# A change to a kernel

A Trainium2 kernel in Tile. Each change is traced through the code before it is run; then its result is given, and at the end why.

## The inputs

From the reference program:

~~~python
kernel_name = 'mk_gps_d2_gnn_r8_7d0531'
~~~

The reference program's inputs, by name, type and shape:

~~~text
x: float32 [6250, 256]
src: int32 [100000]
dst: int32 [100000]
edge_attr_128: float32 [100000, 128]
edge_weight: float32 [100000]
node_vec1: float32 [6250, 1]
node_vec1_n2: float32 [6250, 1]
L0_gnn_c1_w1: float32 [256, 256]
L0_gnn_c1_b1: float32 [256]
L0_gnn_c1_w2: float32 [256, 256]
L0_gnn_c1_b2: float32 [256]
L0_gnn_c1_g: float32 [256]
L0_gnn_c1_b: float32 [256]
L0_gnn_bn1_g: float32 [256]
L0_gnn_bn1_b: float32 [256]
L0_gnn_c2_w1: float32 [256, 256]
L0_gnn_c2_b1: float32 [256]
L0_gnn_c2_w2: float32 [256, 256]
L0_gnn_c2_b2: float32 [256]
L0_gnn_c2_g: float32 [256]
L0_gnn_c2_b: float32 [256]
L0_gnn_bn2_g: float32 [256]
L0_gnn_bn2_b: float32 [256]
L0_mix_kln_weight: float32 [8, 1, 32]
L0_mix_kln_bias: float32 [8, 1, 32]
L0_mix_vln_weight: float32 [8, 1, 32]
L0_mix_vln_bias: float32 [8, 1, 32]
L0_ffn_gamma: float32 [256]
L0_ffn_beta: float32 [256]
L0_ffn_Wr: float32 [256, 8]
L0_ffn_br: float32 [8]
L0_ffn_W1: float32 [8, 256, 512]
L0_ffn_b1: float32 [8, 512]
L0_ffn_W2: float32 [8, 512, 256]
L0_ffn_b2: float32 [8, 256]
L1_gnn_z_in: float32 [512, 256]
L1_gnn_z_out: float32 [512, 256]
L1_gnn_W_cent: float32 [1, 256]
L1_gnn_b_cent: float32 [256]
L1_gnn_W_vor: float32 [1, 256]
L1_gnn_b_vor: float32 [256]
L1_gnn_W_sum: float32 [128, 256]
L1_gnn_b_sum: float32 [256]
L1_mix_W_qkv: float32 [256, 384]
L1_mix_W_out: float32 [128, 256]
L1_mix_b_out: float32 [256]
L1_ffn_W_gat: float32 [256, 16]
L1_ffn_att_src: float32 [4, 4]
L1_ffn_att_dst: float32 [4, 4]
L1_ffn_b_gat: float32 [16]
L1_ffn_ln_gamma: float32 [16]
L1_ffn_ln_beta: float32 [16]
L1_ffn_W1: float32 [4, 256, 512]
L1_ffn_b1: float32 [4, 512]
L1_ffn_W2: float32 [4, 512, 256]
L1_ffn_b2: float32 [4, 256]
L1_ffn_edge_index: int32 [2, 131072]
~~~

## The kernel

This version passes the check below. Parts that the changes do not touch are left out, as marked.

~~~python
from contextlib import ExitStack
import concourse.bass as bass
import concourse.tile as tile
from concourse import mybir
from concourse.masks import make_identity
BF16 = mybir.dt.bfloat16
F32 = mybir.dt.float32
I32 = mybir.dt.int32
AF = mybir.ActivationFunctionType
OP = mybir.AluOpType
AX = mybir.AxisListType
PSUM = bass.MemoryType.PSUM
DRAM = bass.MemoryType.DRAM
DVE = mybir.EngineType.DVE
P = 128
N = 6250
NT = 49
NP = NT * P
LAST = N - (NT - 1) * P
C = 256
E1 = 100000
W1C = 782
E2 = 131072
W2C = E2 // P
SLOTS = W1C + NT - 1
SG = -(-SLOTS // P)
EDGE_BITS, EDGE_ONE = 17, 1 << 30
NODE_BITS, NODE_ONE = 13, 1 << 26
EPS = 1e-5
BIG = 3.0e38
FAR = 1.5e38
SHORT, SHORT_CH = 800, 80
LONG_CH = 64
OUT_OF_LIST = 1 << 20
Q = 4
GE = 4
NG = -(-W1C // GE)
RING = 15
AHEAD = 8
NP_MASK = 8191
class Net:
    def __init__(self, ctx, tc, a, out):
        self.ctx, self.tc, self.nc, self.a, self.out = ctx, tc, tc.nc, a, out
        self.const = ctx.enter_context(tc.tile_pool(name="const", bufs=1))
        self.dram = ctx.enter_context(tc.tile_pool(name="dram", bufs=1, space=DRAM))
        self.scat = 0
        self.behind = None
    def psum(self, mm, es):
        self.banks = {"mm": mm, "es": es, "kv": 1, "numbers": 1}
        return self.tc.tile_pool(name="ps", bufs=1, space=PSUM)
    def mm(self, name="mm"):
        return self.ps.tile([P, 512], F32, tag=name, name=name, bufs=self.banks[name])
    def tr(self):
        return self.mm()
    def back(self):
        return self.ps.tile([P, 2, 512], F32, tag="back", name="back", bufs=1)
    def bcast(self, src, n):
        return bass.AP(tensor=src.tensor, offset=src.offset, ap=[[0, P], [1, n]])
    def vec(self, pool, name, n=C):
        t = pool.tile([P, n], F32, name=f"v_{name}")
        self.nc.sync.dma_start(t, self.bcast(self.a[name], n))
        return t
    def row(self, pool, name, n=C):
        t = pool.tile([1, n], F32, name=f"r_{name}")
        self.nc.sync.dma_start(t, bass.AP(tensor=self.a[name].tensor, offset=self.a[name].offset, ap=[[n, 1], [1, n]]))
        return t
    def col(self, pool, name):
        t = pool.tile([P, 2], F32, name=f"c_{name}")
        self.nc.sync.dma_start(t, self.a[name].rearrange("(j p) -> p j", p=P))
        return t
# ... lines 71 to 98 left out
    def transpose2(self, dst, src):
# ... lines 100 to 103 left out
        nc.scalar.copy(dst, pt[:, :C].rearrange("p (j r) -> p j r", j=2))
# ... lines 105 to 109 left out
    def layernorm(self, pool, dst, src):
# ... lines 111 to 116 left out
        nc.vector.tensor_scalar(dst, src, mv[:, 0:1], r, op0=OP.subtract, op1=OP.mult)
    def dense(self, ps, xT, w, bias=None, rows=P):
        nc = self.nc
        if bias is not None:
            nc.tensor.matmul(ps, lhsT=self.ones[0:1, :rows], rhs=bias, start=True, stop=False)
        for j in range(2):
            nc.tensor.matmul(ps, lhsT=xT[:, j, :], rhs=w[:, j, :], start=(bias is None and j == 0), stop=(j == 1))
    def step(self, us):
# ... lines 125 to 131 left out
    def after_this(self, *works):
        self.ahead = 0.0
        def chain():
            for w in works:
                yield from w
        self.behind = chain()
# ... lines 138 to 142 left out
    def bitonic(self, x, y, out):
# ... lines 144 to 148 left out
        def plain(src, dst, d):
            (a, b), (lo, hi) = halves(src, d), halves(dst, d)
            nc.vector.tensor_tensor(lo, a, b, op=OP.min)
            nc.vector.tensor_tensor(hi, a, b, op=OP.max)
        def turned(src, dst, d):
            v = src.rearrange("p (n b h d) -> p n b h d", b=2, h=2, d=d)
            w = dst.rearrange("p (n b h d) -> p n b h d", b=2, h=2, d=d)
# ... lines 156 to 159 left out
        def across(src, dst):
# ... lines 161 to 163 left out
            for i in range(2):
                nc.scalar.copy(dst[:, i * 512:(i + 1) * 512], ps[:, i, :])
# ... lines 166 to 220 left out
    def list_of(self, dst, flat, extra):
# ... lines 222 to 224 left out
        nc.sync.dma_start(dst[0:P - 1, 0:w], bass.AP(tensor=flat.tensor, offset=flat.offset,
                                                     ap=[[W1C, P - 1], [1, w]]))
        nc.sync.dma_start(dst[P - 1:P, 0:tail], flat[(P - 1) * W1C:E1].rearrange("(p w) -> p w", p=1))
    def keyed_by(self, node, x, y):
# ... lines 229 to 234 left out
        nc.vector.memset(xi[:, W1C:W2C], (((NP - 1) << EDGE_BITS) | EDGE_ONE))
# ... lines 236 to 238 left out
    def ordered(self):
        nc, tc = self.nc, self.tc
        self.by_dst = self.dram.tile([SG * P, P], I32, name="by_dst")
        self.by_dst_w = self.dram.tile([SG * P, P], F32, name="by_dst_w")
        flat, flat_w = (t.rearrange("r e -> (r e)") for t in (self.by_dst, self.by_dst_w))
        with tc.tile_pool(name="ordered", bufs=1, side="right") as sp:
            d = sp.tile([P, W1C + 1], I32, name="d")
            nc.vector.memset(d[96:P, :], 1 << 20)
            self.list_of(d, self.a["dst"], 1)
# ... lines 248 to 259 left out
            nc.vector.tensor_reduce(falls, fall, axis=AX.X, op=OP.max)
# ... lines 261 to 275 left out
            unsorted = nc.values_load(flag[0:1, 0:1], min_val=0, max_val=1)
            with tc.If(unsorted > 0):
                with tc.tile_pool(name="unsorted", bufs=1, side="right") as up:
                    x = up.tile([P, W2C], F32, name="ux")
                    y = up.tile([P, W2C], F32, name="uy")
# ... lines 281 to 285 left out
                    num = up.tile([P, W2C], I32, name="unum")
                    nc.vector.tensor_scalar(num, xi, (1 << EDGE_BITS) - 1, None, op0=OP.bitwise_and)
                    nc.vector.tensor_scalar(num, num, E1 - 1, None, op0=OP.min)
                    us = up.tile([P, W2C], I32, name="us")
                    uw = up.tile([P, W2C], F32, name="uw")
                    for c in range(W2C):
                        for dst, name in ((us, "src"), (uw, "edge_weight")):
                            self.gather(dst[:, c:c + 1], self.a[name].rearrange("(e o) -> e o", o=1), num[:, c:c + 1])
# ... lines 294 to 297 left out
                    full = SG * P * P // W2C
                    nc.sync.dma_start(flat.rearrange("(p w) -> p w", w=W2C), us[0:full, :])
                    nc.sync.dma_start(flat_w.rearrange("(p w) -> p w", w=W2C), uw[0:full, :])
    def slots(self, sp, keys, bits):
        nc = self.nc
        last = sp.tile([P, SG], I32, name="last", tag="last")
        nc.sync.dma_start(last, keys[0:SG * P, P - 1:P].rearrange("(g p) o -> p (g o)", p=P))
        nc.vector.tensor_scalar(last, last, bits + 7, 63, op0=OP.logical_shift_right, op1=OP.bitwise_and)
        lf = sp.tile([P, SG], F32, name="lf", tag="lf")
        nc.vector.tensor_copy(lf, last)
# ... lines 308 to 327 left out
        nc.vector.tensor_reduce(tile_of, ge, axis=AX.X, op=OP.add)
        nc.vector.tensor_scalar(tile_of, tile_of, -1.0, None, op0=OP.add)
        at = sp.tile([P, SG], I32, name="at", tag="at")
        nc.vector.tensor_sub(at, num, tile_of)
        nc.vector.tensor_scalar(tile_of, tile_of, float(P), None, op0=OP.mult)
# ... lines 333 to 344 left out
    def slot_rows(self, sp, keys, at, tile_of, g, bits, top, outs):
# ... lines 346 to 355 left out
        for i, dst in enumerate(outs):
            nc.tensor.transpose(pt[:, i * P:(i + 1) * P], lowf[:, i, :], self.ident)
            nc.vector.tensor_copy(dst[:, g * P:(g + 1) * P], pt[:, i * P:(i + 1) * P])
    def groups(self, sp, keys, bits, top, outs, name):
# ... lines 360 to 372 left out
        nc.vector.tensor_reduce(most, far, axis=AX.X, op=OP.max)
# ... lines 374 to 393 left out
    def upright(self, src, dst):
        nc = self.nc
        for g0 in range(0, SG, 4):
# ... lines 397 to 400 left out
            w = min(n * P, dst.shape[1] - g0 * P)
            nc.vector.tensor_copy(dst[:, g0 * P:g0 * P + w], pt[:, 0:w])
    def dst_groups(self, pool):
# ... lines 404 to 407 left out
        with tc.tile_pool(name="dgroups", bufs=1) as sp:
            self.base1, self.wide1 = self.groups(sp, self.by_dst, NODE_BITS, N - 1, (self.src_of, self.node_of),
                                                 "dst")
# ... lines 411 to 413 left out
    def sort_src(self, pool):
        nc = self.nc
        self.by_src = self.dram.tile([E2 // P, P], I32, name="by_src")
        x = pool.tile([P, W2C], F32, name="sx")
        y = pool.tile([P, W2C], F32, name="sy")
# ... lines 419 to 427 left out
    def sort_gat(self, pool):
        nc = self.nc
        self.by_gat = self.dram.tile([P, W2C], I32, name="by_gat")
        ei = self.a["L1_ffn_edge_index"]
        x = pool.tile([P, W2C], F32, name="sx")
        y = pool.tile([P, W2C], F32, name="sy")
# ... lines 434 to 446 left out
    def src_groups(self):
        with self.tc.tile_pool(name="sgroups", bufs=1) as sp:
            self.base2, self.wide2 = self.groups(sp, self.by_src, EDGE_BITS, E1 - 1, (self.edge_of, self.from_of),
                                                 "src")
    def place(self, base, k):
        return self.nc.values_load(base[0:1, k:k + 1], engines=[DVE], min_val=0, max_val=NP - P,
                                   skip_runtime_bounds_check_because="clamped to the nodes on the chip")
    def window(self, acc, deg, base, k, ps, h):
        nc = self.nc
        r = self.place(base, k)
        if h:
            dst = acc[:, :, bass.ds(r, P)]
            nc.vector.tensor_tensor(dst, dst, ps[:, 0:h * P].rearrange("p (j n) -> p j n", j=h), op=OP.add)
        if deg is not None:
            d = deg[0:1, bass.ds(r, P)]
            nc.vector.tensor_tensor(d, d, ps[0:1, h * P:(h + 1) * P], op=OP.add)
    def edge_product(self, ps, rows, hot, deg, h, first, last):
        nc = self.nc
        for j in range(h):
            nc.tensor.matmul(ps[:, j * P:(j + 1) * P], lhsT=rows[:, j * P:(j + 1) * P], rhs=hot,
                             start=(first and j == 0), stop=(last and j == h - 1))
# ... lines 468 to 472 left out
    def mark(self, dst, node, w=None):
        if w is None:
            self.nc.vector.tensor_scalar(dst, self.numbers, node, None, op0=OP.is_equal)
        else:
            self.nc.vector.tensor_scalar(dst, self.numbers, node, w, op0=OP.is_equal, op1=OP.mult)
    def edge_pass(self, pool, acc, deg, table, idx, node, w, base, us):
# ... lines 479 to 485 left out
        for k in range(W1C + far):
            if k < W1C:
                self.gather(ring[k % RING], table, idx[:, k:k + 1])
# ... lines 489 to 496 left out
            if i >= 0:
                g = i // GE
                first, last = i % GE == 0, i % GE == GE - 1 or i == W1C - 1
                if first:
                    sums[g] = self.mm("es")
                self.edge_product(sums[g], ring[i % RING], hots[i % len(hots)], deg, h, first, last)
# ... lines 503 to 508 left out
    def edge_pass_if(self, wide, acc, deg, table, keys, bits, top, weights):
        nc, tc = self.nc, self.tc
        h = 0 if acc is None else acc.shape[1]
        flag = nc.values_load(wide[0:1, 0:1], min_val=0, max_val=1)
        with tc.If(flag > 0):
            with tc.tile_pool(name="slots", bufs=1, side="right") as sp:
# ... lines 515 to 519 left out
                idx = sp.tile([P, SG * P], I32, name="sidx")
                node = sp.tile([P, SG * P], F32, name="snode")
                w = None if weights is None else sp.tile([P, SG * P], F32, name="sw")
                for g in range(SG):
                    self.slot_rows(sp, keys, at, tile_of, g, bits, top, (idx, node))
                    if w is not None:
                        wr = sp.tile([P, P], F32, name="swrow", bufs=2)
                        self.gather(wr, weights, at[:, g:g + 1])
# ... lines 528 to 530 left out
                for k in range(SLOTS):
                    r = None
                    if h:
                        r = sp.tile([P, h * P], F32, name="sring", bufs=4)
                        self.gather(r, table, idx[:, k:k + 1])
# ... lines 536 to 545 left out
    def node_column(self, row, name, dst):
        nc = self.nc
        flat = self.dram.tile([NT, P], F32, name=f"flat_{name}")
        nc.sync.dma_start(flat.rearrange("(o t) p -> o (t p)", o=1), row)
        with self.tc.tile_pool(name="column", bufs=1, side="right") as sp:
# ... lines 551 to 554 left out
            nc.vector.tensor_copy(dst, pt[:, 0:NT])
    def gat_places(self, sp):
        nc = self.nc
        self.gfirst = self.const.tile([P, NT], I32, name="gfirst")
        self.glast = self.const.tile([P, NT], I32, name="glast")
        places = self.dram.tile([NP + 1, 1], F32, name="places")
# ... lines 561 to 571 left out
        junk = sp.tile([P, W2C], BF16, name="gjunk")
# ... lines 573 to 581 left out
        for t in range(NT + 2):
            if t < NT:
                r = sp.tile([P, W2C], F32, name="grow", bufs=3)
                self.gather(r.bitcast(I32), self.by_gat, run[:, t:t + 1])
                late.append(r)
            if t >= 2:
                nc.vector.tensor_scalar(junk, late[t - 2], least[:, t - 2:t - 1], None, op0=OP.is_lt, op1=OP.add,
                                        accum_out=inside[:, t - 2:t - 1])
            yield 1.7
        first = runs
        nc.vector.scalar_tensor_tensor(first, runs, float(W2C), inside, op0=OP.mult, op1=OP.add)
        total = sp.tile([1, 1], F32, name="gtotal")
        nc.vector.memset(total, float(E2))
        nc.sync.dma_start(places[0:NP, :].rearrange("(t p) o -> p (t o)", p=P), first)
        nc.sync.dma_start(places[NP:NP + 1, :], total)
        end = sp.tile([P, NT], F32, name="gend")
        nc.sync.dma_start(end, places[1:NP + 1, :].rearrange("(t p) o -> p (t o)", p=P))
        none = inside
        nc.vector.tensor_tensor(none, first, end, op=OP.is_equal)
        past = sp.tile([P, 1], F32, name="gpast")
        nc.vector.tensor_scalar(past, self.lane, LAST - 0.5, None, op0=OP.is_gt)
        nc.vector.tensor_tensor(none[:, NT - 1:NT], none[:, NT - 1:NT], past, op=OP.max)
        nc.vector.tensor_scalar(none, none, float(OUT_OF_LIST), None, op0=OP.mult)
        nc.vector.tensor_add(self.gfirst, first, none)
        nc.vector.scalar_tensor_tensor(self.glast, end, -1.0, none, op0=OP.add, op1=OP.add)
        yield 1.0
    def scatter(self, table, addr, w, row_of, limit):
        nc, tc = self.nc, self.tc
        key = f"scatter{self.scat}"
        self.scat += 1
        for c in range(w):
            i = nc.gpsimd.indirect_dma_start(
                out=table, out_offset=bass.IndirectOffsetOnAxis(ap=addr[:, c:c + 1], axis=0),
                in_=row_of(c), in_offset=None, bounds_check=limit - 1, oob_is_err=False)
            if c:
                tc.declare_no_dep(i.ins, group=key, reason="each edge has a row of its own")
            tc.add_to_no_dep_group(key, i.ins)
    def gather(self, dst, table, idx):
        self.nc.gpsimd.indirect_dma_start(
            out=dst, out_offset=None, in_=table, in_offset=bass.IndirectOffsetOnAxis(ap=idx, axis=0))
    def clear(self, table, pool, k, n, step):
        nc = self.nc
        t = pool.tile([P, step * n], F32, name="clear")
        nc.vector.memset(t, 0.0)
        view = table.rearrange("(p k) n -> p (k n)", p=P)
        for k0 in range(0, k, step):
            nc.scalar.dma_start(view[:, k0 * n:(k0 + step) * n], t)
    def load_x(self):
        nc = self.nc
        self.xa = self.const.tile([P, NT, C], F32, name="xa")
        nc.vector.memset(self.xa[:, NT - 1, :], 0.0)
        for t0 in range(0, NT - 1, 8):
            nc.sync.dma_start(self.xa[:, t0:t0 + 8, :],
                              self.a["x"][t0 * P:(t0 + 8) * P, :].rearrange("(t p) c -> p t c", p=P))
        nc.sync.dma_start(self.xa[0:LAST, NT - 1, :], self.a["x"][(NT - 1) * P:N, :])
    def hidden(self, pool, t, xt, w, b):
        nc = self.nc
        ph = self.mm()
        self.dense(ph[:, :C], xt, w)
        h = pool.tile([P, C], F32, name="h", bufs=3)
        nc.vector.tensor_add(h, ph[:, :C], b)
        nc.scalar.activation(h, h, AF.Relu)
        nc.sync.dma_start(self.table[t * P:(t + 1) * P, :], h)
    def first(self, pool):
        nc, tc = self.nc, self.tc
        self.table = self.dram.tile([NP, C], F32, name="table")
        self.xn = self.dram.tile([NP, C], F32, name="xn")
        self.xnT = self.dram.tile([P, 2, NP], F32, name="xnT")
        self.spread = self.dram.tile([E2, 4], F32, name="spread")
        w1 = self.weight(pool, "L0_gnn_c1_w1")
        b1 = self.vec(pool, "L0_gnn_c1_b1")
        for t in range(NT):
            xn = pool.tile([P, C], F32, name="xn_t", bufs=3)
            self.layernorm(pool, xn, self.xa[:, t, :])
            nc.scalar.dma_start(self.xn[t * P:(t + 1) * P, :], xn)
            xt = pool.tile([P, 2, P], F32, name="xt", bufs=3)
            self.transpose2(xt, xn)
            nc.scalar.dma_start(self.xnT[:, :, t * P:(t + 1) * P], xt)
            self.hidden(pool, t, xt, w1, b1)
    def mix0(self, pool):
        nc = self.nc
        kw, kb = self.vec(pool, "L0_mix_kln_weight"), self.vec(pool, "L0_mix_kln_bias")
# ... lines 664 to 666 left out
        for t in range(NT):
# ... lines 668 to 673 left out
            nc.vector.tensor_reduce(s, x3, axis=AX.X, op=OP.add)
# ... lines 675 to 682 left out
            nc.vector.tensor_reduce(q, sq, axis=AX.X, op=OP.add)
# ... lines 684 to 689 left out
            for dst, w, b in ((k_, kw, kb), (v_, vw, vb)):
                nc.vector.tensor_mul(dst, d2, w)
                nc.vector.tensor_add(dst, dst, b)
# ... lines 693 to 736 left out
    def aggregate(self, layer, us):
        nc = self.nc
        with self.tc.tile_pool(name="degree", bufs=1) as dp:
# ... lines 740 to 743 left out
            with self.tc.tile_pool(name="edges", bufs=1) as ep, self.tc.tile_pool(name="behind", bufs=1) as bp:
                if layer == 1:
                    self.after_this(self.mix0(bp), self.sort_src(bp))
                else:
                    self.after_this(self.out_degrees(bp, deg), self.sort_gat(bp))
                with self.tc.manual_schedule():
                    for _ in self.edge_pass(ep, self.BT, mine, self.table, self.src_of, self.node_of, self.w_of,
                                            self.base1, us):
                        self.step(us)
# ... lines 753 to 755 left out
                self.edge_pass_if(self.wide2, None, deg, None, self.by_src, EDGE_BITS, E1 - 1, None)
            self.node_column(deg, str(layer), self.indeg if layer == 1 else self.outdeg)
    def convolve(self, pool, layer):
        nc = self.nc
        w2 = self.weight(pool, f"L0_gnn_c{layer}_w2")
        b2 = self.col(pool, f"L0_gnn_c{layer}_b2")
        g1, a1 = self.col(pool, f"L0_gnn_c{layer}_g"), self.col(pool, f"L0_gnn_c{layer}_b")
        g2, a2 = self.col(pool, f"L0_gnn_bn{layer}_g"), self.col(pool, f"L0_gnn_bn{layer}_b")
        BT = self.BT
        ng = -(-NT // Q)
        st = [pool.tile([P, 2, ng, 6], F32, name=f"bst{i}") for i in range(2)]
        for i, (t, n, m) in enumerate(self.quads()):
            at = slice(t * P, (t + n) * P)
            ph = [self.mm(), self.mm("es")]
            for jo in range(2):
                for j in range(2):
                    nc.tensor.matmul(ph[jo][:, 0:n * P], lhsT=w2[:, j, jo * P:(jo + 1) * P], rhs=BT[:, j, at],
                                     start=(j == 0), stop=(j == 1))
            for jo in range(2):
                v = BT[:, jo, at]
                nc.scalar.activation(v, ph[jo][:, 0:n * P], AF.Identity, bias=b2[:, jo:jo + 1])
                self.stats(st[0], jo, i, v, n, m)
        scales = self.bn_scale(pool, st[0], g1, a1)
        for i, (t, n, m) in enumerate(self.quads()):
            for jo in range(2):
                v = BT[:, jo, t * P:(t + n) * P]
                nc.scalar.activation(v, v, AF.Relu, scale=scales[jo][0], bias=scales[jo][1])
                self.stats(st[1], jo, i, v, n, m)
        return self.bn_scale(pool, st[1], g2, a2)
    def convolutions(self):
        nc, tc = self.nc, self.tc
        self.indeg = self.const.tile([P, NT], F32, name="indeg")
        self.outdeg = self.const.tile([P, NT], F32, name="outdeg")
        with tc.tile_pool(name="conv", bufs=1) as pool:
            self.dst_groups(pool)
            with tc.tile_pool(name="first", bufs=1) as fp:
                self.first(fp)
                self.clear(self.spread, fp, W2C, 4, 256)
            BT = self.BT
            w1 = self.weight(pool, "L0_gnn_c2_w1")
            b1 = self.vec(pool, "L0_gnn_c2_b1")
            self.aggregate(1, 0.75)
            self.src_groups()
            scales = self.convolve(pool, 1)
            for t, n, m in self.quads():
                for jo in range(2):
                    v = BT[:, jo, t * P:(t + n) * P]
                    nc.scalar.activation(v, v, AF.Relu, scale=scales[jo][0], bias=scales[jo][1])
                for q in range(n):
                    self.hidden(pool, t + q, BT[:, :, (t + q) * P:(t + q + 1) * P], w1, b1)
            self.aggregate(2, 0.65)
            return self.convolve(pool, 2)
    def moments(self, pool, mv, t):
        nc = self.nc
        st = pool.tile([P, 6], F32, name="mst", bufs=4)
        nc.vector.bn_stats(st, self.xa[:, t, :])
        nc.vector.bn_aggr(mv[:, t, :], st)
    def norms(self, pool, name):
        return [pool.tile([P, NT, 2], F32, name=f"mv_{name}")] + [
            pool.tile([P, NT], F32, name=f"{x}_{name}") for x in ("sd", "rs", "nm")]
    def invert(self, norms, a, b):
        nc = self.nc
        mv, sd, r, nm = norms
        nc.vector.reciprocal(r[:, a:b], sd[:, a:b])
        nc.vector.scalar_tensor_tensor(nm[:, a:b], mv[:, a:b, 0], -1.0, r[:, a:b], op0=OP.mult, op1=OP.mult)
    def normed(self, z, norms, t, n):
        nc = self.nc
        mv, sd, r, nm = norms
        for q in range(n):
            nc.scalar.activation(z[:, q, :], self.xa[:, t + q, :], AF.Identity, scale=r[:, t + q:t + q + 1],
                                 bias=nm[:, t + q:t + q + 1])
    def turned(self, z, n):
        out = []
        for j in range(2):
            pt = self.mm()
# ... lines 831 to 834 left out
    def gating(self, scales, g):
# ... lines 836 to 838 left out
        with tc.tile_pool(name="gate0", bufs=1) as pool:
# ... lines 840 to 904 left out
    def top2(self, pool, lg, ne, g):
# ... lines 906 to 909 left out
        for i in range(2):
            m = pool.tile([P, NT], F32, name=f"t2m{i}")
            nc.vector.tensor_reduce(m, lg, axis=AX.X, op=OP.max)
# ... lines 913 to 917 left out
            nc.vector.tensor_reduce(f, c, axis=AX.X, op=OP.min)
# ... lines 919 to 935 left out
    def experts(self, pool, pre, ne, xT, g, us=0.0):
# ... lines 937 to 939 left out
        before = None
        blocks = [(e, t, n) for e in range(ne) for t, n, _ in self.quads()]
        with self.tc.manual_schedule():
            for block in blocks + [None]:
                if block is not None:
                    e, t, n = block
                    if t == 0:
                        w1 = pool.tile([P, 2, 512], F32, name="mw1", bufs=2)
                        nc.sync.dma_start(w1, a[pre + "W1"][e].rearrange("(j p) h -> p j h", p=P))
                        w2 = pool.tile([P, 4, C], F32, name="mw2", bufs=2)
                        nc.sync.dma_start(w2, a[pre + "W2"][e].rearrange("(c p) d -> p c d", p=P))
# ... lines 951 to 953 left out
                for c in range(4):
                    if block is not None:
                        ph = self.mm()
                        for j in range(2):
                            nc.tensor.matmul(ph[:, :n * P], lhsT=w1[:, j, c * P:(c + 1) * P],
                                             rhs=xT[:, j, t * P:(t + n) * P], start=(j == 0), stop=(j == 1))
                        nc.scalar.activation(hT[:, c, :n * P], ph[:, :n * P], AF.Gelu, bias=b1[:, e, c:c + 1])
                        self.step(us)
                    if before is not None and c < before[2]:
# ... lines 963 to 972 left out
                        self.step(us)
                before = None if block is None else (e, t, n, hT, w2, b2)
            self.finish()
    def out_degrees(self, pool, deg):
        nc = self.nc
        for k0 in range(0, W1C, 8):
# ... lines 979 to 988 left out
            for i in range(m):
                r = self.place(self.base2, k0 // GE + i)
                d = deg[0:1, bass.ds(r, P)]
# ... lines 992 to 996 left out
    def alone(self, work):
        with self.tc.tile_pool(name="alone", bufs=1, side="right") as pool:
            yield from work(pool)
    def node_terms(self, pool):
        nc, a = self.nc, self.a
        self.terms = self.dram.tile([NP, C], F32, name="terms")
# ... lines 1003 to 1014 left out
        idx = pool.tile([P, 2, NT], I32, name="zidx")
        nc.vector.tensor_scalar(idx[:, 0, :], self.indeg, 511.0, None, op0=OP.min)
        nc.vector.tensor_scalar(idx[:, 1, :], self.outdeg, 511.0, None, op0=OP.min)
        yield 4.0
        begun = None
        for t in list(range(NT)) + [None]:
            if t is not None:
# ... lines 1022 to 1027 left out
                for i, name in enumerate(("L1_gnn_z_in", "L1_gnn_z_out")):
                    self.gather(z[i], a[name], idx[:, i, t:t + 1])
# ... lines 1030 to 1042 left out
    def middle(self, scales, sums):
# ... lines 1044 to 1049 left out
        with self.tc.tile_pool(name="edge", bufs=1) as edge:
            self.after_this(self.edge_sums(edge), self.alone(self.gat_places), self.alone(self.node_terms))
            with self.tc.tile_pool(name="ffn0", bufs=1) as pool:
# ... lines 1053 to 1055 left out
    def mix1(self, pool):
# ... lines 1057 to 1076 left out
        with tc.manual_schedule():
            for i in range(nq + 2):
# ... lines 1079 to 1088 left out
                if at(i - 2):
# ... lines 1090 to 1093 left out
                    nc.vector.tensor_reduce(tops[:, i - 2:i - 1], pk[:, 0:k], axis=AX.X, op=OP.max)
                    nc.scalar.copy(kT[:, t * P:t * P + n * P], pk[:, 0:n * P])
            top = pool.tile([P, 1], F32, name="top")
            nc.vector.tensor_reduce(top, tops, axis=AX.X, op=OP.max, negate=True)
# ... lines 1098 to 1119 left out
        nc.vector.tensor_reduce(total, parts, axis=AX.X, op=OP.add)
# ... lines 1121 to 1139 left out
    def between(self):
# ... lines 1141 to 1143 left out
        self.yT = self.dram.tile([P, 2, NP], F32, name="yT")
        self.tab = self.dram.tile([NP, 24], F32, name="gtab")
        m1, sd1 = self.norms1[0], self.norms1[1]
        with tc.tile_pool(name="nodes1", bufs=1) as pool:
            self.mixed = pool.tile([P, 2, C], F32, name="mixed")
            with tc.tile_pool(name="mix1", bufs=1) as mp:
                self.mix1(mp)
            hs = pool.tile([P, NT, 24], F32, name="hs")
# ... lines 1152 to 1157 left out
            for i, x in enumerate(("src", "dst")):
# ... lines 1159 to 1161 left out
                nc.vector.tensor_reduce(wg[:, :, 16 + 4 * i:20 + 4 * i], by.rearrange("p j (h e) -> p j h e", h=4),
                                        axis=AX.X, op=OP.add)
# ... lines 1164 to 1173 left out
            with tc.manual_schedule():
                load(0)
                load(1)
                for i in range(nq + 4):
# ... lines 1178 to 1201 left out
                            x = self.xa[:, t + q, :]
                            nc.vector.scalar_tensor_tensor(x, x, m1[:, t + q, 0:1], own[:, q, :],
                                                           op0=OP.add, op1=OP.add)
                        for q in range(n):
                            self.moments(pool, mv, t + q)
                    if at(i - 2):
                        t, n = at(i - 2)
                        ys[i - 2] = pool.tile([P, Q, C], F32, name="y1", bufs=2)
                        self.normed(ys[i - 2], norms, t, n)
                    if at(i - 3):
                        t, n = at(i - 3)
                        y = ys.pop(i - 3)
                        yt = yts[i - 3] = pool.tile([P, 2, Q * P], F32, name="yt", bufs=2)
                        for j, pt in enumerate(self.turned(lambda q: y[:, q, :], n)):
                            nc.scalar.copy(yt[:, j, 0:n * P], pt)
                        nc.sync.dma_start(self.yT[:, :, t * P:(t + n) * P], yt[:, :, 0:n * P])
                    if at(i - 4):
                        t, n = at(i - 4)
                        yt = yts.pop(i - 4)
                        ph = self.mm()
                        for q in range(n):
                            self.dense(ph[:, q * 24:(q + 1) * 24], yt[:, :, q * P:(q + 1) * P], wg)
                        nc.vector.tensor_copy(hs[:, t:t + n, :], ph[:, 0:n * 24].rearrange("p (t e) -> p t e", e=24))
            nc.sync.dma_start(self.tab.rearrange("(t p) c -> p t c", p=P), hs)
            self.scatter(self.spread, self.gfirst, NT, lambda t: hs[:, t, 20:24], E2)
    def gat(self):
        nc, tc = self.nc, self.tc
        tab = self.tab
        self.gates = self.const.tile([P, NT, 4], F32, name="gates1")
        long = self.const.tile([1, 1], I32, name="glong")
        at = P * SHORT
        nc.sync.dma_start(long, self.by_gat[at // W2C:at // W2C + 1, at % W2C:at % W2C + 1])
        nc.vector.tensor_scalar(long, long, NODE_BITS, NP_MASK, op0=OP.logical_shift_right, op1=OP.bitwise_and)
        nc.vector.tensor_scalar(long, long, N - 0.5, None, op0=OP.is_lt)
# ... lines 1236 to 1263 stand in the diff
        for i, (t, n, _) in enumerate(self.quads()):
            if i == 5:
                return
            self.fetch_outputs(pool, t, n)
    def fetch_outputs(self, pool, t, n):
        y = pool.tile([P, 4, Q, C], F32, name="yes", bufs=5)
        for e in range(4):
# ... lines 1271 to 1278 stand in the diff
        lst = pool.tile([P, W], I32, name="glist")
        nc.vector.tensor_scalar(lst, key, (1 << NODE_BITS) - 1, None, op0=OP.bitwise_and)
        nc.vector.tensor_scalar(lst, lst, N - 1, None, op0=OP.min)
        nc.vector.tensor_scalar(key, key, NODE_BITS, NP_MASK, op0=OP.logical_shift_right, op1=OP.bitwise_and)
        head = pool.tile([P, 1], I32, name="ghead")
        nc.vector.tensor_scalar(head, key[:, 0:1], NP - 1, None, op0=OP.min)
        hd = pool.tile([P, 24], F32, name="hd")
        self.gather(hd, tab, head)
        dstf = pool.tile([P, W + 1], F32, name="dstf")
        nc.vector.tensor_copy(dstf[:, 1:], key)
        shift = pool.tile([P, P], F32, name="shift")
        nc.vector.tensor_scalar(shift, self.iota, -1.0, self.lane, op0=OP.add, op1=OP.is_equal)
        lastn = pool.tile([P, 1], F32, name="lastn")
        nc.vector.tensor_scalar(lastn, dstf[:, W:], 1.0, None, op0=OP.add)
        pl = self.tr()
        nc.tensor.matmul(pl[:, 0:1], lhsT=shift, rhs=lastn, start=True, stop=True)
        nc.vector.tensor_scalar(dstf[:, 0:1], pl[:, 0:1], -1.0, None, op0=OP.add)
        nc.vector.tensor_tensor(fl[:, 0:1], dstf[:, 0:1], dstf[:, 1:2], op=OP.is_equal)
        new = key.bitcast(F32)
        nc.vector.tensor_scalar(new, dstf[:, 1:], dstf[:, 1:2], None, op0=OP.is_equal, op1=OP.add,
                                accum_out=fl[:, 1:2])
        stay = pool.tile([P, W], F32, name="stay")
# ... lines 1301 to 1307 stand in the diff
            nc.sync.dma_start(marks, marked[:, k0:k0 + CH, :])
            ad = pool.tile([P, 4, CH], F32, name="ad", bufs=2)
            for h in range(4):
                nc.vector.tensor_tensor_scan(ad[:, h, :], stay[:, k0:k0 + CH], marks[:, :, h],
                                             hd[:, 20 + h:21 + h] if prev is None else prev[2][:, h, CH - 1:CH],
                                             op0=OP.mult, op1=OP.add)
            e = pool.tile([P, 4, CH], F32, name="ge", bufs=2)
            nc.vector.tensor_add(e, g[:, :, 16:20].rearrange("p k h -> p h k"), ad)
            nc.vector.scalar_tensor_tensor(e, e, 0.2, e, op0=OP.mult, op1=OP.max)
            m = pool.tile([P, 4, CH + 1], F32, name="gm_", bufs=2)
            if prev is None:
                nc.vector.memset(m[:, :, 0:1], -FAR)
            else:
                nc.vector.tensor_copy(m[:, :, 0:1], prev[0][:, :, CH:CH + 1])
            for h in range(4):
                nc.vector.tensor_tensor_scan(m[:, h, 1:], new[:, k0:k0 + CH], e[:, h, :], m[:, h, 0:1],
                                             op0=OP.add, op1=OP.max)
            d = pool.tile([P, 4, CH], F32, name="gd", bufs=2)
            nc.vector.tensor_add(d, m[:, :, 0:CH], new[:, k0:k0 + CH].unsqueeze(1).to_broadcast([P, 4, CH]))
            nc.vector.tensor_sub(d, d, m[:, :, 1:])
            nc.scalar.activation(d, d, AF.Exp)
            nc.vector.tensor_sub(e, e, m[:, :, 1:])
            nc.scalar.activation(e, e, AF.Exp)
            yield
            msg = pool.tile([P, 4, 4, CH], F32, name="msg", bufs=1)
            nc.vector.tensor_mul(msg, g[:, :, 0:16].rearrange("p k (h e) -> p h e k", h=4),
                                 e.unsqueeze(2).to_broadcast([P, 4, 4, CH]))
            s = pool.tile([P, CH, 24], F32, name="gs", bufs=2)
            for c in range(20):
                h = c // 4 if c < 16 else c - 16
                nc.vector.tensor_tensor_scan(
                    s[:, :, c], d[:, h, :], msg[:, h, c % 4, :] if c < 16 else e[:, h, :],
                    0.0 if prev is None else prev[1][:, CH - 1, c:c + 1], op0=OP.mult, op1=OP.add)
            nc.scalar.copy(s[:, :, 20:24].rearrange("p k h -> p h k"), m[:, :, 1:])
# ... lines 1342 to 1348 stand in the diff
            for k0 in range(0, W, CH):
                g = pool.tile([P, CH, 24], F32, name="G", bufs=bufs)
                for i in range(CH):
                    self.gather(g[:, i, :], tab, lst[:, k0 + i:k0 + i + 1])
                    self.step(share)
                    if chunk is not None and i in (CH // 2, CH // 2 + 8):
                        next(chunk)
                chunk = work(k0, g, self.prev)
            self.finish()
# ... lines 1358 to 1366 stand in the diff
        nc.vector.tensor_copy(tail[:, 1, 0:16].rearrange("p (h e) -> p h e", h=4),
                              top.unsqueeze(2).to_broadcast([P, 4, 4]))
        nc.vector.tensor_copy(tail[:, 1, 16:20], top)
        nc.vector.tensor_scalar(fl[:, 2:3], fl[:, 1:2], float(W), fl[:, 0:1], op0=OP.is_equal, op1=OP.mult)
        nc.vector.tensor_scalar(fl[:, 2:3], fl[:, 2:3], -1.0, FAR, op0=OP.add, op1=OP.mult)
        nc.vector.tensor_copy(tail[:, 2, :], fl[:, 2:3].to_broadcast([P, 20]))
        nc.vector.tensor_scalar(fl[:, 3:4], fl[:, 0:1], -float(OUT_OF_LIST), float(OUT_OF_LIST - 1),
                                op0=OP.mult, op1=OP.add)
        nc.vector.tensor_add(fl[:, 3:4], fl[:, 3:4], fl[:, 1:2])
        nc.vector.scalar_tensor_tensor(at, self.lane, float(W), fl[:, 3:4], op0=OP.mult, op1=OP.add)
        pt = self.tr()
        for i in range(3):
            nc.tensor.transpose(pt[0:20, i * P:(i + 1) * P], tail[:, i, :], self.ident)
        tt = pool.tile([20, 3, P], F32, name="tt")
        nc.vector.tensor_copy(tt, pt[0:20, 0:3 * P].rearrange("p (i r) -> p i r", i=3))
        km = pool.tile([20, P + 1], F32, name="km")
        ks = pool.tile([20, P + 1], F32, name="ks")
        nc.vector.memset(km[:, 0:1], -FAR)
        nc.vector.memset(ks[:, 0:1], 0.0)
        nc.vector.tensor_tensor_scan(km[:, 1:], tt[:, 2, :], tt[:, 1, :], -FAR, op0=OP.add, op1=OP.max)
        kd = pool.tile([20, P], F32, name="kd")
        nc.vector.tensor_add(kd, km[:, 0:P], tt[:, 2, :])
        nc.vector.tensor_sub(kd, kd, km[:, 1:])
        nc.scalar.activation(kd, kd, AF.Exp)
        nc.vector.tensor_sub(tt[:, 1, :], tt[:, 1, :], km[:, 1:])
        nc.scalar.activation(tt[:, 1, :], tt[:, 1, :], AF.Exp)
        nc.vector.tensor_mul(tt[:, 0, :], tt[:, 0, :], tt[:, 1, :])
        nc.vector.tensor_tensor_scan(ks[:, 1:], kd, tt[:, 0, :], 0.0, op0=OP.mult, op1=OP.add)
        pk = self.tr()
        nc.tensor.transpose(pk[:, 0:20], ks[:, 0:P], self.ident[0:20, 0:20])
# ... lines 1397 to 1407 stand in the diff
                              part[:, 20:24].unsqueeze(2).to_broadcast([P, 4, 4]))
        nc.vector.tensor_copy(pm[:, 0, 16:20], part[:, 20:24])
        nc.vector.tensor_tensor(pm[:, 1, :], pm[:, 0, :], pk[:, 32:52], op=OP.max)
        nc.vector.tensor_copy(full[:, 20:24], pm[:, 1, 16:20])
        nc.vector.tensor_sub(pm[:, 0, :], pm[:, 0, :], pm[:, 1, :])
        nc.vector.tensor_tensor(pm[:, 1, :], pk[:, 32:52], pm[:, 1, :], op=OP.subtract)
        nc.scalar.activation(pm[:, 0:2, :], pm[:, 0:2, :], AF.Exp)
        nc.vector.tensor_mul(full[:, 0:20], part[:, 0:20], pm[:, 0, :])
# ... lines 1416 to 1426 stand in the diff
        nc.vector.tensor_add(es, hs[:, :, 16:20], hs[:, :, 20:24])
        nc.vector.scalar_tensor_tensor(es, es, 0.2, es, op0=OP.mult, op1=OP.max)
        nc.vector.tensor_tensor(mx, es, X[:, :, 20:24], op=OP.max)
        nc.vector.tensor_sub(es, es, mx)
        nc.scalar.activation(es, es, AF.Exp)
        nc.vector.tensor_tensor(am, X[:, :, 20:24], mx, op=OP.subtract)
        nc.scalar.activation(am, am, AF.Exp)
        def times(dst, h, e, n):
            for i in range(4):
                nc.vector.tensor_mul(dst[:, :, 4 * i:4 * i + 4], h[:, :, 4 * i:4 * i + 4],
                                     e[:, :, i:i + 1].to_broadcast([P, n, 4]))
        S = X[:, :, 0:16]
        times(S, S, am, NT)
        times(tmp, hs, es, NT)
        nc.vector.tensor_add(S, S, tmp)
        nc.vector.tensor_mul(am, am, X[:, :, 16:20])
        nc.vector.tensor_add(es, es, am)
        nc.vector.tensor_scalar(es, es, 1e-16, None, op0=OP.add)
        nc.vector.reciprocal(am, es)
        times(tmp, S, am, NT)
        bg, ga, be = (self.vec(pool, f"L1_ffn_{x}", 16) for x in ("b_gat", "ln_gamma", "ln_beta"))
        sh = [P, NT, 16]
        nc.vector.tensor_add(tmp, tmp, bg.unsqueeze(1).to_broadcast(sh))
        m = pool.tile([P, NT], F32, name="gm")
        nc.vector.tensor_reduce(m, tmp, axis=AX.X, op=OP.add)
        nc.vector.tensor_scalar(m, m, 1.0 / 16, None, op0=OP.mult)
        nc.vector.tensor_sub(tmp, tmp, m.unsqueeze(2).to_broadcast(sh))
        sq = pool.tile(sh, F32, name="gsq")
        nc.vector.tensor_mul(sq, tmp, tmp)
        nc.vector.tensor_reduce(m, sq, axis=AX.X, op=OP.add)
        nc.scalar.activation(m, m, AF.Sqrt, bias=self.eps, scale=1.0 / 16)
        nc.vector.reciprocal(m, m)
        nc.vector.tensor_mul(tmp, tmp, m.unsqueeze(2).to_broadcast(sh))
        nc.vector.tensor_mul(tmp, tmp, ga.unsqueeze(1).to_broadcast(sh))
        nc.vector.tensor_add(tmp, tmp, be.unsqueeze(1).to_broadcast(sh))
        score = pool.tile([P, NT, 4], F32, name="score")
        nc.vector.tensor_reduce(score, tmp.rearrange("p t (h e) -> p t e h", h=4), axis=AX.X, op=OP.add)
        nc.vector.tensor_scalar(score, score, 0.25, None, op0=OP.mult)
        self.top2(pool, score, 4, self.gates)
    def all_experts(self, pool, w1, w2):
# ... lines 1467 to 1470 left out
        nc.sync.dma_start(b2, bass.AP(tensor=a["L1_ffn_b2"].tensor, offset=a["L1_ffn_b2"].offset,
# ... lines 1472 to 1480 left out
        before = None
        blocks = [(t, n, e) for t, n, _ in self.quads() for e in range(4)]
        for block in blocks + [None]:
# ... lines 1484 to 1492 left out
            for c in range(4):
                if block is not None:
                    ph = self.mm()
                    for j in range(2):
                        nc.tensor.matmul(ph[:, :n * P], lhsT=w1[:, e, j, c * P:(c + 1) * P], rhs=xt[:, j, :n * P],
# ... lines 1498 to 1500 left out
                if before is not None and c < before[1]:
                    t0, n0, e0, h0 = before
                    po = self.mm()
                    for i in range(4):
                        nc.tensor.matmul(po[:, :C], lhsT=h0[:, i, c * P:(c + 1) * P], rhs=w2[:, e0, i, :],
# ... lines 1506 to 1528 left out
    def run(self):
# ... lines 1530 to 1533 left out
        with tc.tile_pool(name="keep", bufs=1, side="right") as keep, ExitStack() as until:
            self.BT = keep.tile([P, 2, NP], F32, name="BT")
            with self.psum(2, 2) as self.ps:
                self.count_up()
                lists = until.enter_context(tc.tile_pool(name="lists", bufs=1, side="right"))
# ... lines 1539 to 1542 left out
            with tc.tile_pool(name="sums", bufs=1) as sums:
# ... lines 1544 to 1551 left out
_INS = [
    "x", "src", "dst", "edge_attr_128", "edge_weight", "node_vec1", "node_vec1_n2",
# ... lines 1554 to 1560 left out
    "L1_ffn_ln_gamma", "L1_ffn_ln_beta", "L1_ffn_W1", "L1_ffn_b1", "L1_ffn_W2", "L1_ffn_b2",
# ... lines 1562 to 1578 left out
~~~

## The check

Each version is built for the chip and then run in the instruction-level simulator with its race detector on. The run must end, and the outputs must be finite and agree with the reference within bounds. A version can fail by a data race, a semaphore race, a deadlock, NaN or inf, wrong values, a read of memory that it has not written, or a refusal by the build. The simulator fills memory that was never written with NaN and refuses most reads of bytes that still belong to an earlier tile. Tile gives a tile its slot at its first write; tiles of one tag take their slots in the order in which the code first writes them, while other ready work may be reordered; a deadlock over slots is found when the kernel is built. The race detector takes semaphore waits and drains, with what follows from them, as order. Queue order serves between TensorE's matmuls and transposes, except in the row-tile case below; on another engine it does not order a compute instruction's write after an earlier compute instruction's read, whatever the distance. It also counts as data races, when nothing orders them, two engines on one PSUM bank and 32-partition quadrant, reads included; two matmuls from different row tiles of one tiling mode into one bank and quadrant; and two Pool instructions in which different Q7 cores both read or both write the same 16 partitions, the cores being counted from each operand's start partition. A wait on an engine's compute instruction covers its earlier compute instructions. Most reads of SBUF or PSUM bytes last written under another tensor's name are refused, padding included.

## Change 1, to the kernel above

~~~diff
--- before.py
+++ after.py
@@ -1236,28 +1236,23 @@
         with tc.tile_pool(name="gat", bufs=1) as pool:
             hs = pool.tile([P, NT, 24], F32, name="own")
             nc.scalar.dma_start(hs, tab.rearrange("(t p) c -> p t c", p=P))
-            w1 = pool.tile([P, 4, 2, 512], F32, name="lw1")
-            w2 = pool.tile([P, 4, 4, C], F32, name="lw2")
-            for i in range(4):
-                nc.sync.dma_start(w1[:, i], self.a["L1_ffn_W1"][i].rearrange("(j p) h -> p j h", p=P))
-                nc.sync.dma_start(w2[:, i], self.a["L1_ffn_W2"][i].rearrange("(c p) d -> p c d", p=P))
             self.ye = self.dram.tile([4, NP, C], F32, name="ye")
-            more = nc.values_load(long[0:1, 0:1], min_val=0, max_val=1)
-            with tc.If(more > 0) as branch:
-                self.attention(hs, tab, (w1, w2), W2C, LONG_CH, 2)
-            with branch.Else():
-                self.attention(hs, tab, (w1, w2), SHORT, SHORT_CH, 3)
-    def attention(self, hs, tab, weights, W, CH, bufs):
-        nc, tc = self.nc, self.tc
-        with tc.tile_pool(name="glist", bufs=1) as pool:
-            rows = self.dram.tile([P * W, 24], F32, name=f"grows{W}")
-            fl, at = pool.tile([P, 4], F32, name="fl"), pool.tile([P, 1], I32, name="at")
-            last = pool.tile([P, 24], F32, name="glast_rows")
+            rows = self.dram.tile([E2, 24], F32, name="grows")
             with tc.tile_pool(name="gwork", bufs=1) as wp:
-                self.scans(wp, fl, last, tab, rows, weights, W, CH, bufs)
+                w1 = wp.tile([P, 4, 2, 512], F32, name="lw1")
+                w2 = wp.tile([P, 4, 4, C], F32, name="lw2")
+                for i in range(4):
+                    nc.sync.dma_start(w1[:, i], self.a["L1_ffn_W1"][i].rearrange("(j p) h -> p j h", p=P))
+                    nc.sync.dma_start(w2[:, i], self.a["L1_ffn_W2"][i].rearrange("(c p) d -> p c d", p=P))
+                self.after_this(self.all_experts(wp, w1, w2))
+                self.scans(wp, tab, rows, SHORT, SHORT_CH, 3)
             with tc.tile_pool(name="gend", bufs=1) as ep:
                 self.prefetch(ep)
-                self.scores(ep, fl, at, last, hs, rows, W)
+                more = nc.values_load(long[0:1, 0:1], min_val=0, max_val=1)
+                with tc.If(more > 0):
+                    with tc.tile_pool(name="glong", bufs=1, side="right") as lp:
+                        self.scans(lp, tab, rows, W2C, LONG_CH, 2)
+                self.scores(ep, hs, rows)
                 self.ffn1(ep)
     def prefetch(self, pool):
         self.read = {}
@@ -1271,8 +1266,10 @@
             self.nc.sync.dma_start(y[:, e, 0:n, :],
                                    self.ye[e, t * P:(t + n) * P, :].rearrange("(t p) c -> p t c", p=P))
         self.read[t] = y
-    def scans(self, pool, fl, last, tab, rows, weights, W, CH, bufs):
-        nc = self.nc
+    def scans(self, pool, tab, rows, W, CH, bufs):
+        nc = self.nc
+        fl = pool.tile([P, 4], F32, name="fl")
+        last = pool.tile([P, 24], F32, name="glast_rows")
         flat = self.by_gat.rearrange("p w -> (p w)")
         key = pool.tile([P, W], I32, name="gkey")
         nc.sync.dma_start(key, flat[0:P * W].rearrange("(p w) -> p w", p=P))
@@ -1301,7 +1298,7 @@
         nc.vector.tensor_tensor(stay, dstf[:, 0:W], dstf[:, 1:], op=OP.is_equal)
         nc.vector.tensor_scalar(new, stay, -1.0, FAR, op0=OP.add, op1=OP.mult)
         marked = self.spread[0:P * W, :].rearrange("(p k) n -> p k n", p=P)
-        view = rows.rearrange("(p k) n -> p k n", p=P)
+        view = rows[0:P * W, :].rearrange("(p k) n -> p k n", p=P)
         prev = None
         def work(k0, g, prev):
             marks = pool.tile([P, CH, 4], F32, name="marks", bufs=2)
@@ -1342,7 +1339,6 @@
             nc.sync.dma_start(view[:, k0:k0 + CH, :], s)
             self.prev = m, s, ad
             yield
-        self.after_this(self.all_experts(pool, *weights))
         share = 412.0 / W
         self.prev = chunk = None
         with self.tc.manual_schedule():
@@ -1358,9 +1354,14 @@
             for _ in chunk:
                 pass
         nc.vector.tensor_copy(last, self.prev[1][:, CH - 1, :])
-    def scores(self, pool, fl, at, last, hs, rows, W):
-        nc = self.nc
-        tmp = pool.tile([P, NT, 16], F32, name="gtmp2")
+        self.carry(pool, fl, last, rows, W)
+    def rows_at(self, dst, rows, idx, n):
+        self.nc.gpsimd.indirect_dma_start(
+            out=dst, out_offset=None, in_=rows, in_offset=bass.IndirectOffsetOnAxis(ap=idx, axis=0),
+            bounds_check=n - 1, oob_is_err=False)
+    def carry(self, pool, fl, last, rows, W):
+        nc = self.nc
+        at = pool.tile([P, 1], I32, name="at")
         tail = pool.tile([P, 3, 20], F32, name="tail")
         nc.vector.tensor_copy(tail[:, 0, :], last[:, 0:20])
         top = last[:, 20:24]
@@ -1397,11 +1398,7 @@
         nc.tensor.transpose(pk[:, 32:52], km[:, 0:P], self.ident[0:20, 0:20])
         part = pool.tile([P, 24], F32, name="part")
         nc.vector.memset(part, 0.0)
-        def rows_at(dst, idx):
-            return nc.gpsimd.indirect_dma_start(
-                out=dst, out_offset=None, in_=rows, in_offset=bass.IndirectOffsetOnAxis(ap=idx, axis=0),
-                bounds_check=P * W - 1, oob_is_err=False)
-        rows_at(part, at)
+        self.rows_at(part, rows, at, P * W)
         full = pool.tile([P, 24], F32, name="full")
         pm = pool.tile([P, 3, 20], F32, name="pm")
         nc.vector.tensor_copy(pm[:, 0, 0:16].rearrange("p (h e) -> p h e", h=4),
@@ -1416,11 +1413,14 @@
         nc.vector.tensor_mul(pm[:, 2, :], pm[:, 1, :], pk[:, 0:20])
         nc.vector.tensor_add(full[:, 0:20], full[:, 0:20], pm[:, 2, :])
         self.scatter(rows, at, 1, lambda c: full, P * W)
+    def scores(self, pool, hs, rows):
+        nc = self.nc
+        tmp = pool.tile([P, NT, 16], F32, name="gtmp2")
         X = pool.tile([P, NT, 24], F32, name="X")
         nc.vector.memset(X[:, :, 0:20], 0.0)
         nc.vector.memset(X[:, :, 20:24], -FAR)
         for t in range(NT):
-            rows_at(X[:, t, :], self.glast[:, t:t + 1])
+            self.rows_at(X[:, t, :], rows, self.glast[:, t:t + 1], E2)
         es = pool.tile([P, NT, 4], F32, name="es")
         mx = pool.tile([P, NT, 4], F32, name="mx")
         am = pool.tile([P, NT, 4], F32, name="am")
~~~

### Trace

1. The diff, hunk by hunk.
   - `gat`: `w1`, `w2` move from pool `gat` into `gwork`. One DRAM tile `rows` `[E2, 24]` replaces `grows{W}`. The short `scans` always runs. The long one runs under `tc.If(more > 0)` in a new right-side pool `glong`, opened inside `gend` after `prefetch`.
   - `scans`: allocates `fl` and `last` itself, slices `rows[0:P * W, :]`, drops `after_this`, and ends by calling `carry`.
   - `rows_at` becomes a method with bound `n`. `carry` gets `at`. `scores` keeps `X` and gathers with bound `E2`.

2. Names moved. `fl` is written at columns 0 to 3 in `scans` and `carry` before use: `fl[:, 0:1]` by `is_equal`, `fl[:, 1:2]` by `accum_out`, 2 and 3 in `carry`. `last` is written by `tensor_copy(last, self.prev[1][:, CH - 1, :])` before `self.carry(...)`. `at` is written by `scalar_tensor_tensor(at, self.lane, ...)` before `rows_at(part, rows, at, P * W)`. These close.

3. Does `scores` read unwritten bytes of `rows`? After the short run, rows 0 to 102399 are written (128 × 800). In 10 chunks of 80, `view[:, k0:k0 + CH, :]` covers k0 = 0, 80, ..., 720. The bound is now 131071, so an index between 102400 and 131071 would be read. `glast` is `end - 1 + none`, and `none` is 2^20 for an empty node or one past N. For a real node, `end - 1` is the place of its last edge in sorted order. `long` is computed from the key at place 102400, with `is_lt` N - 0.5. If that key's node is `N` or more, all real places lie below 102400. If it is real, the If runs and writes all 131072 rows: 16 chunks of 64 on 128 partitions. An index of 2^20 - 1 or more exceeds 131071 and is skipped, leaving `X` at its memsets. No unwritten row is fetched.

4. The short run on long data. It leaves a truncated carry, and its `scatter(rows, at, 1, ...)` changes some row ends. The long run rewrites every row through `view` and then does its own carry. Reads and writes go to the one tile `rows`, so Tile's tracking sees RAW and WAW. The scatter key differs for each call through `self.scat += 1`. `spread` is only read. Values hold.

5. The background work. `self.after_this(self.all_experts(wp, w1, w2))` stands before the short `scans`; `self.finish()` within it drains the chain while `wp` is open. `prefetch` therefore reads `ye` after its writers are traced. In the long run `self.step(share)` meets a finished chain. The bodies of `step` and `finish` are left out, so that is not settled; an exhausted generator is a plausible state, no more.

6. Engines and memory. The weights' loads still go through `nc.sync` before `all_experts`. The gather in `rows_at` keeps its Pool queue and DRAM source. PSUM use still goes through `self.tr()`, tag `mm`, and no new bank appears. No new operand is illegal.

7. Space at the new nesting. Does `glong` fit beside `gend`? The passing code never had the prefetched outputs and the scan buffers open together: `gwork` closed before `gend` opened. Now `lp` is opened while `ep` holds `yes`. Bytes per partition of `glong`, with W = 1024 and CH = 64, small tiles rounded up to 32:
   - `gkey`, `glist`, `stay`: 3 × 4096 = 12288; `dstf` 4128; `shift` 512; `fl`, `glast_rows`, `ghead`, `hd`, `lastn`: 32 + 96 + 32 + 96 + 32 = 288.
   - `marks`, `ad`, `ge`, `gd`, two each of 1024: 8192; `gm_` 2 × 1056 = 2112; `msg` 4096.
   - `gs` 2 × 6144 = 12288; `G` 2 × 6144 = 12288.
   - `carry`: `at` 32, `tail` 256, `tt` 1536, `km` and `ks` 1088, `kd` 512, `part` and `full` 192, `pm` 256, making 3872.
   - Sum: 12288 + 4128 + 512 + 288 + 8192 + 2112 + 4096 + 24576 + 3872 = 60064.

8. The rest at that moment.
   - `gend`: `yes` is 4 × 4 × 256 × 4 = 16384, with 5 buffers 81920. `scores` adds `gtmp2` 3136, `X` 4704, `es`, `mx`, `am` at 800 each (2400), three vectors 192, `gm` 224, `gsq` 3136, `score` 800: 14592. Sum 96512, with `top2` and `ffn1` not counted.
   - `gat`: `own` 49 × 24 × 4 = 4704.
   - `const`: `xa` 49 × 256 × 4 = 50176; `gfirst`, `glast`, `indeg`, `outdeg` 4 × 224 = 896; `gates1` 800; `glong` 32. Sum 51904.
   - Total: 60064 + 96512 + 4704 + 51904 = 213184.

9. The limit. The Trainium skill's SBUF page gives 224 KiB active less 16 KiB of descriptor scratch, about 208 KiB usable. The printed tiles already exceed it by a few hundred bytes. `t2m0` and `t2m1` from `top2` add about 448, and the identity, iota and ones tiles used by name add more in the constants. `ffn1`'s body is in left-out lines.

10. Does the total contradict the passing version? There, the `gend` phase held the two weights (2 × 16384 = 32768) in place of the 60064: 213184 - 60064 + 32768 = 185888 plus the uncounted tiles, which fits. The new version adds 27296 net at that peak, while at most about 27,000 was free.

11. Could the excess be avoided? If `gend` took space only for tiles written so far, `yes` alone would stand beside `glong`, and 60064 + 81920 + 4704 + 51904 = 198592 would fit. The pool `ep` is open across the If, with one slot set per tag. Whether its later tags are reserved for its whole lifetime is not settled by a printed line. The If is built whatever its runtime flag, so an untaken branch gives no relief.

12. Weighing. Values, bounds and order trace clean. The riskiest access, the `E2`-bounded gather of `rows`, is closed by the `long` test and `OUT_OF_LIST`. The weak point is `glong` inside `gend`: with `gend` reserved in full, the build would run out of SBUF before anything executes. The forecast is a refusal for lack of space, with a pass as the alternative if the later slots of `gend` can reuse the space freed by `glong`.

Verdict before the run: the build refuses it (chance of passing: 42 in 100).

### Result

The version was refused by the build.

~~~text
ValueError: Not enough space for pool "glong" with 58.65625 kb per partition, max_allocated=0 in MemoryType.SB. There was 49.375 kb per partition left
  Pool allocated at kernel.py:1253
  line 1575, in kernel: with tile.TileContext(nc) as tc, ExitStack() as ctx:
~~~

## Trying a fix

Steps 7 and 8 found it: the 60064 bytes of step 7 are the message's 58.65625 kb for "glong", against 49.375 kb (50560 bytes) left beside `gend`. A repair must free 9504 bytes; running the If between `gwork` and `gend` does so without changing either scan.

~~~diff
--- before.py
+++ after.py
@@ -1247,10 +1247,10 @@
                 self.after_this(self.all_experts(wp, w1, w2))
                 self.scans(wp, tab, rows, SHORT, SHORT_CH, 3)
+            more = nc.values_load(long[0:1, 0:1], min_val=0, max_val=1)
+            with tc.If(more > 0):
+                with tc.tile_pool(name="glong", bufs=1, side="right") as lp:
+                    self.scans(lp, tab, rows, W2C, LONG_CH, 2)
             with tc.tile_pool(name="gend", bufs=1) as ep:
                 self.prefetch(ep)
-                more = nc.values_load(long[0:1, 0:1], min_val=0, max_val=1)
-                with tc.If(more > 0):
-                    with tc.tile_pool(name="glong", bufs=1, side="right") as lp:
-                        self.scans(lp, tab, rows, W2C, LONG_CH, 2)
                 self.scores(ep, hs, rows)
                 self.ffn1(ep)
~~~

With `gend` closed, its 81920 bytes of `yes` alone more than cover the 9504 missing, and `gend` later opens after `glong` has closed. The short scan, the single copy of `scores` and the shared `rows` stay. The remaining risk is a fault that the refusal hid, such as the gather from the partly written `rows`; step 3 argues against it. A pass is likely. Chance of passing: 85 in 100.

The patched version passed the check.

The pass confirms that the long run's pool fits once `gend` is closed; the patched version was not run on a chip. The patch cures the fault for the check. It gives up one part of the change: the loads of `prefetch` now go into a pool, `gend`, that opens after `glong` has closed and lies partly on its bytes, so they cannot overlap a long run. Whether the check's inputs ever took that branch is not shown.

## Why change 1 failed

A pool needs its full size free when it opens; this comes from the message. That every pool still open counts at its full size, later tiles included, is inferred from the bytes that the message gives as left. The 224 KiB less 16 KiB comes from the Trainium skill's SBUF page. The runtime test `more > 0` does not matter, since the pool inside the If is placed when the kernel is built. Before the change, the scan buffers sat in `gwork`, which closed before `gend` opened.

On a chip. The build refuses this version, so no program exists and nothing reaches a chip.

The trace in hindsight. The forecast was right. Step 7 decided it, and step 8's 96512, 4704 and 51904 recount correctly. Step 10 is false in its figures, though not in its conclusion: in the passing version `gend` also held the tiles that `carry` now takes, `tail` to `pm` (3840 bytes), and `glist` held `fl`, `at` and `last` (160). The old count is therefore 189888, not 185888, and the net addition is 23296 against at most about 23,000 free. Taking step 9's limit of about 208 KiB, the message's 50560 bytes left mean about 162,300 in use, about 9,200 above the 153120 counted in step 8; `t2m0`, `t2m1` and tiles in left-out lines, some of which step 9 named, likely make up the rest. Step 11's doubt, whether "`yes` alone would stand beside `glong`", is likely settled against that: such a count leaves about 74,300, not 50560. Step 5 rested on the left-out bodies of `step` and `finish`; the patched version built and passed with the long run's calls to them in place. Its pass bears out the values of steps 3 to 5 only on the path that the inputs took, and which path that was is not shown.

To carry over. When a change opens a scratch pool inside another pool's lifetime, even under a runtime If, add up the padded bytes of the whole pool against everything open there, counting the outer pool's later tiles as well.
